# Two-layer transformer decoder with cross-attention, a recurrent mixer and expert layers

A Trainium2 kernel in Tile, and a series of changes to it. Each change is traced through the code, then its result is given.

The kernel loads its weights into a `const` pool (`heads1` into `setup`), folds the per-head projections of the second cross-attention into `m1` and `n1`, and then walks eight groups of four sequences, held as two [112, 128] token tiles. Each group passes through windowed self-attention, cross-attention over 1500 context rows, an expert layer, a recurrent mixer, a gated cross-attention and a second expert layer, and its rows are stored to `out`. TensorE does the products and transposes into eight PSUM banks, split as four `sc`, two `tr` and two `mm` slots; ScalarE, VectorE and GpSimd read or post-process the results, with GpSimd working on SBUF only. `attend_all` is a three-stage software pipeline: scores of tile t, values of tile t - 1 and output of tile t - 2. Tile inserts every semaphore and hands a slot on only after all accesses to the old tile are done.

## The inputs

The reference program's inputs, by name, type and shape:

~~~text
x: float32 [32, 56, 128]
ctx_1024: float32 [32, 1500, 128]
L0_attn_wq: float32 [128, 128]
L0_attn_bq: float32 [128]
L0_attn_wk: float32 [128, 128]
L0_attn_bk: float32 [128]
L0_attn_wv: float32 [128, 128]
L0_attn_bv: float32 [128]
L0_attn_wo: float32 [128, 128]
L0_attn_bo: float32 [128]
L0_xattn_Wk: float32 [128, 128]
L0_xattn_Wv: float32 [128, 128]
L0_xattn_bv: float32 [128]
L0_xattn_Wq: float32 [128, 128]
L0_xattn_bq: float32 [128]
L0_xattn_Wo: float32 [128, 128]
L0_xattn_bo: float32 [128]
L0_ffn_w_up: float32 [8, 512, 128]
L0_ffn_w_down: float32 [8, 128, 512]
L0_ffn_b_up: float32 [8, 512]
L0_ffn_b_down: float32 [8, 128]
L0_ffn_w_router: float32 [8, 128]
L1_attn_ln_g: float32 [128]
L1_attn_ln_b: float32 [128]
L1_attn_mix_w: float32 [128, 1, 3]
L1_attn_mix_b: float32 [128]
L1_attn_Wi: float32 [128, 128]
L1_attn_bi: float32 [128]
L1_attn_Wsin: float32 [128, 32]
L1_attn_bsin: float32 [32]
L1_attn_Wd: float32 [128, 32]
L1_attn_bd: float32 [32]
L1_attn_Wsel: float32 [128, 32]
L1_attn_bsel: float32 [32]
L1_attn_Wso: float32 [32, 128]
L1_attn_bso: float32 [128]
L1_attn_Wg: float32 [128, 128]
L1_attn_bg: float32 [128]
L1_attn_Wout: float32 [128, 128]
L1_attn_bout: float32 [128]
L1_xattn_ln_gamma: float32 [128]
L1_xattn_ln_beta: float32 [128]
L1_xattn_w_q: float32 [128, 1024]
L1_xattn_w_kv: float32 [128, 2048]
L1_xattn_w_out: float32 [1024, 128]
L1_xattn_b_out: float32 [128]
L1_xattn_gate: float32 [1]
L1_ffn_shared_gate: float32 [256, 128]
L1_ffn_shared_up: float32 [256, 128]
L1_ffn_shared_down: float32 [128, 256]
L1_ffn_gate_w: float32 [8, 128, 256]
L1_ffn_up_w: float32 [8, 128, 256]
L1_ffn_down_w: float32 [8, 256, 128]
L1_ffn_router_w: float32 [8, 128]
L1_ffn_routing_bias: float32 [8]
~~~

## The kernel

This version passes the check below.

~~~python
import math
from contextlib import ExitStack
import concourse.bass as bass
import concourse.tile as tile
from concourse import mybir
from concourse.masks import make_identity
from concourse._compat import with_exitstack
F32 = mybir.dt.float32
AF = mybir.ActivationFunctionType
ALU = mybir.AluOpType
AX = mybir.AxisListType
B, S, D, SK = 32, 56, 128, 1500
G = 4
NG = B // G
T = G * S
NJ = G // 2
TP = 2 * S
H0, DH0, WIN = 16, 8, 32
H1, DH1 = 16, 64
E = 8
U0, U1 = 512, 256
SD = 32
PK, CK = 125, 12
NS, CS = 3, 4
EPS = 1e-5
NEG = -1.0e30
SQ = [
    "wq0", "wk0", "wv0", "wo0", "xq0", "xk0", "xv0", "xo0", "wi1", "wg1", "wout1",
]
C_SIN = len(SQ) * D
C_DEC = C_SIN + SD
C_SEL = C_DEC + SD
C_R0 = C_SEL + SD
C_R1 = C_R0 + E
N_SQ = C_R1 + E
VEC = [
    "bq0", "bk0", "bv0", "xbq0", "xbv0", "lng1", "lnb1", "mixb1", "mw0", "mw1", "mw2",
    "bi1", "bg1", "bso1", "xg1", "xb1",
]
C_BUP = len(VEC)
N_VEC = C_BUP + E * U0 // D
SVEC = ["bsin1", "bdec1", "bsel1"]
ROW = ["bo0", "xbo0", "bout1", "xbo1"]
C_RB = len(ROW) * D
C_GATE = C_RB + E
N_ROW = C_GATE + 1
@with_exitstack
def decoder_kernel(
    ctx: ExitStack,
    tc: tile.TileContext,
    x: bass.AP,
    mem: bass.AP,
    sq_w: bass.AP,
    vecs: bass.AP,
    svecs: bass.AP,
    rows: bass.AP,
    wup0: bass.AP,
    wdn0: bass.AP,
    bdn0: bass.AP,
    wso1: bass.AP,
    heads1: bass.AP,
    shared1: bass.AP,
    gate1: bass.AP,
    up1: bass.AP,
    down1: bass.AP,
    out: bass.AP,
):
    nc = tc.nc
    PSUM = bass.MemoryType.PSUM
    P = 128
    const = ctx.enter_context(tc.tile_pool(name="const", bufs=1))
    p_sc = ctx.enter_context(tc.tile_pool(name="p_sc", bufs=4, space=PSUM))
    p_tr = ctx.enter_context(tc.tile_pool(name="p_tr", bufs=2, space=PSUM))
    p_mm = ctx.enter_context(tc.tile_pool(name="p_mm", bufs=2, space=PSUM))
    def bank(pool, tag):
        return pool.tile([P, 512], F32, tag=tag, name=tag)
    ident = const.tile([P, P], F32, name="ident")
    make_identity(nc, ident)
    vec = const.tile([P, N_VEC], F32, name="vec")
    nc.sync.dma_start(vec, vecs)
    sq = const.tile([P, N_SQ], F32, name="sq")
    for lo, hi in ((0, 4 * D), (4 * D, 8 * D), (8 * D, N_SQ)):
        nc.sync.dma_start(sq[:, lo:hi], sq_w[:, lo:hi])
    row = const.tile([P, N_ROW], F32, name="row")
    nc.sync.dma_start(row, rows.to_broadcast([P, N_ROW]))
    svec = const.tile([SD, len(SVEC)], F32, name="svec")
    nc.sync.dma_start(svec, svecs)
    wso = const.tile([SD, D], F32, name="wso")
    nc.sync.dma_start(wso, wso1)
    bdn = const.tile([E, D], F32, name="bdn")
    nc.sync.dma_start(bdn, bdn0)
    wup = const.tile([P, E * U0], F32, name="wup")
    wdn = const.tile([P, E * U0], F32, name="wdn")
    w_sh = const.tile([P, 3 * U1], F32, name="w_sh")
    w_g1 = const.tile([P, E * U1], F32, name="w_g1")
    w_u1 = const.tile([P, E * U1], F32, name="w_u1")
    w_d1 = const.tile([P, E * U1], F32, name="w_d1")
    m1 = const.tile([P, H1, D], F32, name="m1")
    n1 = const.tile([P, H1, D], F32, name="n1")
    def sqw(name):
        i = SQ.index(name)
        return sq[:, i * D : (i + 1) * D]
    def vcol(name):
        i = VEC.index(name)
        return vec[:, i : i + 1]
    def rowb(name):
        i = ROW.index(name)
        return row[:TP, i * D : (i + 1) * D]
    hmask = const.tile([P, H0], F32, name="hmask")
    nc.gpsimd.memset(hmask, 1.0)
    nc.gpsimd.affine_select(
        out=hmask, in_=hmask, compare_op=ALU.is_ge, fill=0.0, base=0,
        pattern=[[-DH0, H0]], channel_multiplier=1,
    )
    nc.gpsimd.affine_select(
        out=hmask, in_=hmask, compare_op=ALU.is_ge, fill=0.0, base=DH0 - 1,
        pattern=[[DH0, H0]], channel_multiplier=-1,
    )
    wmask = const.tile([TP, TP], F32, name="wmask")
    nc.gpsimd.memset(wmask, 0.0)
    for base, step, mult in ((WIN, -1, 1), (WIN, 1, -1)):
        nc.gpsimd.affine_select(
            out=wmask, in_=wmask, compare_op=ALU.is_ge, fill=NEG, base=base,
            pattern=[[step, TP]], channel_multiplier=mult,
        )
    nc.gpsimd.affine_select(
        out=wmask[:, :S], in_=wmask[:, :S], compare_op=ALU.is_ge, fill=NEG,
        base=S - 1, pattern=[[0, S]], channel_multiplier=-1,
    )
    nc.gpsimd.affine_select(
        out=wmask[:, S:], in_=wmask[:, S:], compare_op=ALU.is_ge, fill=NEG,
        base=-S, pattern=[[0, S]], channel_multiplier=1,
    )
    eid = const.tile([TP, NJ, E], F32, name="eid")
    nc.gpsimd.iota(
        eid, pattern=[[0, NJ], [1, E]], base=0, channel_multiplier=0,
        allow_small_or_imprecise_dtypes=True,
    )
    eid_far = const.tile([TP, NJ, E], F32, name="eid_far")
    nc.gpsimd.tensor_scalar(eid_far, eid, float(E), None, ALU.add)
    mhalf = const.tile([P, 1], F32, name="mhalf")
    nc.gpsimd.memset(mhalf, -0.5)
    tgate = const.tile([P, 1], F32, name="tgate")
    nc.scalar.activation(tgate, row[:, C_GATE : C_GATE + 1], AF.Tanh)
    gbias = const.tile([TP, D], F32, name="gbias")
    nc.gpsimd.tensor_scalar(gbias, rowb("xbo1"), tgate[:TP], None, ALU.mult)
    with tc.tile_pool(name="setup", bufs=1) as setup:
        hw = setup.tile([P, 4, H1 // 2, D], F32, name="hw")
        nc.gpsimd.dma_start(hw, heads1)
        nc.gpsimd.dma_start(wup, wup0)
        nc.gpsimd.dma_start(wdn, wdn0)
        for dst, a, b, sc in ((m1, 0, 1, DH1**-0.5), (n1, 2, 3, 1.0)):
            for q in range(2):
                for par in range(2):
                    ps = bank(p_mm, "mm")
                    r0 = par * DH1
                    for i in range(4):
                        nc.tensor.matmul(
                            ps[:, i * D : (i + 1) * D],
                            lhsT=hw[r0 : r0 + DH1, a, 4 * q + i, :],
                            rhs=hw[r0 : r0 + DH1, b, 4 * q + i, :],
                            start=True, stop=True,
                        )
                    nc.vector.tensor_scalar_mul(
                        dst[:, 8 * q + par : 8 * q + 8 : 2, :],
                        ps.rearrange("p (h d) -> p h d", h=4), sc,
                    )
    nc.gpsimd.dma_start(w_sh, shared1)
    nc.gpsimd.dma_start(w_g1, gate1)
    nc.gpsimd.dma_start(w_u1, up1)
    nc.gpsimd.dma_start(w_d1, down1)
    mempool = ctx.enter_context(tc.tile_pool(name="mem", bufs=G))
    big = ctx.enter_context(tc.tile_pool(name="big", bufs=4))
    wide = ctx.enter_context(tc.tile_pool(name="wide", bufs=7))
    tok = ctx.enter_context(tc.tile_pool(name="tok", bufs=8))
    hid = ctx.enter_context(tc.tile_pool(name="hid", bufs=2))
    one = ctx.enter_context(tc.tile_pool(name="one", bufs=1))
    two = ctx.enter_context(tc.tile_pool(name="two", bufs=2))
    tiny = ctx.enter_context(tc.tile_pool(name="tiny", bufs=4))
    def big_tile():
        return big.tile([P, H0 * TP], F32, tag="big", name="big")
    def wide_tile():
        return wide.tile([P, T], F32, tag="wide", name="wide")
    def tok_tile():
        return tok.tile([TP, D], F32, tag="tok", name="tok")
    def pair(t, j):
        return t[:, j * TP : (j + 1) * TP]
    def linear(lhsT, rhs, n, m=P):
        ps = bank(p_mm, "mm")
        nc.tensor.matmul(ps[:m, :n], lhsT=lhsT, rhs=rhs, start=True, stop=True)
        return ps[:m, :n]
    def affine(out, in_, bias, scale=1.0):
        nc.scalar.activation(out, in_, AF.Identity, bias=bias, scale=scale)
    def transposed(tiles):
        ps = bank(p_tr, "tr")
        for j, t in enumerate(tiles):
            nc.tensor.transpose(pair(ps, j), t, ident[:TP, :TP])
        return ps[:, :T]
    def to_features(tiles):
        t = wide_tile()
        nc.any.tensor_copy(t, transposed(tiles))
        return t
    def normalize(r):
        st = tiny.tile([TP, 6], F32, tag="st", name="st")
        nc.vector.bn_stats(st, r)
        mv = tiny.tile([TP, 2], F32, tag="mv", name="mv")
        nc.vector.bn_aggr(mv, st)
        rs = tiny.tile([TP, 1], F32, tag="rs", name="rs")
        nc.gpsimd.tensor_scalar(rs, mv[:, 1:2], EPS, None, ALU.add)
        nc.gpsimd.tensor_tensor(rs, rs, mhalf[:TP], ALU.pow)
        y = tok_tile()
        nc.vector.tensor_scalar(y, r, mv[:, 0:1], rs, ALU.subtract, ALU.mult)
        return y
    def plus(a, b):
        r = tok_tile()
        nc.vector.tensor_tensor(r, a, b, ALU.add)
        return r
    def ahead(a, b):
        r = tok_tile()
        nc.gpsimd.tensor_tensor(r, a, b, ALU.add)
        return r
    def self_attention(xs):
        xT = to_features(xs)
        qT, kT, oT = wide_tile(), wide_tile(), wide_tile()
        affine(qT, linear(sqw("wq0"), xT, T), vcol("bq0"))
        affine(kT, linear(sqw("wk0"), xT, T), vcol("bk0"))
        res = [ahead(t, rowb("bo0")) for t in xs]
        trs = []
        for j in range(NJ):
            v = two.tile([TP, D], F32, tag="v", name="v")
            nc.any.tensor_copy(v, linear(pair(xT, j), sqw("wv0"), D, TP))
            kb = big_tile()
            kb3 = kb.rearrange("p (h k) -> p h k", h=H0)
            nc.gpsimd.tensor_tensor(
                kb3,
                pair(kT, j).unsqueeze(1).to_broadcast([P, H0, TP]),
                hmask.unsqueeze(2).to_broadcast([P, H0, TP]),
                ALU.mult,
            )
            s = big_tile()
            s3 = s[:TP].rearrange("p (h k) -> p h k", h=H0)
            for i in range(4):
                ps = bank(p_sc, "sc")
                w = 4 * TP
                nc.tensor.matmul(
                    ps[:TP, :w], lhsT=pair(qT, j), rhs=kb[:, i * w : (i + 1) * w],
                    start=True, stop=True,
                )
                nc.vector.scalar_tensor_tensor(
                    s3[:, 4 * i : 4 * i + 4, :],
                    ps[:TP, :w].rearrange("p (h k) -> p h k", h=4),
                    DH0**-0.5,
                    wmask.unsqueeze(1).to_broadcast([TP, 4, TP]),
                    ALU.mult, ALU.add,
                )
            mx = tiny.tile([TP, H0], F32, tag="mx16", name="mx16")
            nc.vector.tensor_reduce(mx, s3, AX.X, ALU.max)
            nc.gpsimd.tensor_tensor(
                s3, s3, mx.unsqueeze(2).to_broadcast([TP, H0, TP]), ALU.subtract
            )
            nc.scalar.activation(s[:TP], s[:TP], AF.Exp)
            sm = tiny.tile([TP, H0], F32, tag="sm16", name="sm16")
            nc.vector.tensor_reduce(sm, s3, AX.X, ALU.add)
            nc.vector.reciprocal(sm, sm)
            st = big_tile()
            st3 = st[:TP].rearrange("p (h q) -> p h q", h=H0)
            for i in range(4):
                ps = bank(p_tr, "tr")
                for h in range(4):
                    nc.tensor.transpose(
                        ps[:TP, h * TP : (h + 1) * TP], s3[:, 4 * i + h, :], ident[:TP, :TP]
                    )
                nc.any.tensor_copy(st[:TP, i * 4 * TP : (i + 1) * 4 * TP], ps[:TP, : 4 * TP])
            po = bank(p_mm, "mm")
            for h in range(H0):
                c = slice(h * DH0, (h + 1) * DH0)
                nc.tensor.matmul(po[:TP, c], lhsT=st3[:, h, :], rhs=v[:, c], start=True, stop=True)
            o = two.tile([TP, D], F32, tag="o", name="o")
            nc.vector.tensor_tensor(
                o.rearrange("p (h d) -> p h d", h=H0),
                po[:TP, :D].rearrange("p (h d) -> p h d", h=H0),
                sm.unsqueeze(2).to_broadcast([TP, H0, DH0]),
                ALU.mult,
            )
            trs.append(o)
        affine(oT, transposed(trs), vcol("bv0"))
        return [
            normalize(plus(linear(pair(oT, j), sqw("wo0"), D, TP), res[j])) for j in range(NJ)
        ]
    def attend_scores(qT, n, mT):
        mx = tiny.tile([P, NS], F32, tag="mx", name="mx")
        banks = []
        w = CS * PK
        for k in range(NS):
            ps = bank(p_sc, "sc")
            nc.tensor.matmul(
                ps[:n, :w], lhsT=qT, rhs=mT[:, k * w : (k + 1) * w], start=True, stop=True
            )
            nc.vector.tensor_reduce(mx[:n, k : k + 1], ps[:n, :w], AX.X, ALU.max)
            banks.append(ps)
        nm = tiny.tile([P, 1], F32, tag="nm", name="nm")
        nc.vector.tensor_reduce(nm[:n], mx[:n], AX.X, ALU.max, negate=True)
        pr = big_tile()
        for k in range(NS):
            nc.scalar.activation(
                pr[:n, k * w : (k + 1) * w], banks[k][:n, :w], AF.Exp, bias=nm[:n]
            )
        return pr
    def attend_values(pr, n, mN):
        pt = big_tile()[:PK, : CK * P].rearrange("p (c q) -> p c q", c=CK)
        for k in range(NS):
            ps = bank(p_tr, "tr")
            ps3 = ps[:PK].rearrange("p (c q) -> p c q", c=CS)
            for c in range(CS):
                lo = (k * CS + c) * PK
                nc.tensor.transpose(ps3[:, c, :n], pr[:n, lo : lo + PK], ident[:n, :n])
            dst = pt[:, k * CS : (k + 1) * CS, :n]
            if k == 0:
                nc.scalar.copy(dst, ps3[:, :, :n])
            else:
                nc.vector.tensor_copy(dst, ps3[:, :, :n])
        po = bank(p_mm, "mm")
        for c in range(CK):
            nc.tensor.matmul(
                po[:n, : D + 1], lhsT=pt[:, c, :n], rhs=mN[:, c, :],
                start=(c == 0), stop=(c == CK - 1),
            )
        rz = tiny.tile([P, 1], F32, tag="rz", name="rz")
        nc.vector.reciprocal(rz[:n], po[:n, D : D + 1])
        o = two.tile([P, D], F32, tag="ao", name="ao")
        nc.scalar.activation(o[:n], po[:n, :D], AF.Copy, scale=rz[:n])
        return o
    def attend_out(o, n, dst):
        ps = bank(p_tr, "tr")
        nc.tensor.transpose(ps[:, :n], o[:n], ident[:n, :n])
        nc.vector.tensor_copy(dst, ps[:, :n])
    def attend_all(tiles, n):
        pr, o = {}, {}
        for t in range(len(tiles) + 2):
            if t < len(tiles):
                queries, (mT, _), _ = tiles[t]
                pr[t] = attend_scores(queries(), n, mT)
            if 0 <= t - 1 < len(tiles):
                o[t - 1] = attend_values(pr.pop(t - 1), n, tiles[t - 1][1][1])
            if 0 <= t - 2:
                attend_out(o.pop(t - 2), n, tiles[t - 2][2]())
    def load_context(b):
        mN = mempool.tile([PK, CK, D + 1], F32, tag="mN", name="mN")
        nc.gpsimd.memset(mN[:, :, D : D + 1], 1.0)
        nc.sync.dma_start(mN[:, :, :D], mem[b].rearrange("(p c) d -> p c d", p=PK))
        mT = mempool.tile([P, CK * PK], F32, tag="mT", name="mT")
        w = CS * PK
        for k in range(NS):
            ps = bank(p_tr, "tr")
            for c in range(CS):
                nc.tensor.transpose(
                    ps[:, c * PK : (c + 1) * PK], mN[:, k * CS + c, :D], ident[:PK, :PK]
                )
            nc.any.tensor_copy(mT[:, k * w : (k + 1) * w], ps[:, :w])
        return mT, mN
    def cross_attention_0(xs, mems):
        xT = to_features(xs)
        qp, qT, oT, vT = wide_tile(), wide_tile(), wide_tile(), wide_tile()
        affine(qp, linear(sqw("xq0"), xT, T), vcol("xbq0"))
        nc.scalar.mul(qT, linear(sqw("xk0"), qp, T), 1.0 / math.sqrt(D))
        res = [ahead(t, rowb("xbo0")) for t in xs]
        cols = [slice(b * S, (b + 1) * S) for b in range(G)]
        attend_all(
            [(lambda c=c: qT[:, c], m, lambda c=c: oT[:, c]) for c, m in zip(cols, mems)], S
        )
        affine(vT, linear(sqw("xv0"), oT, T), vcol("xbv0"))
        return [
            normalize(plus(linear(pair(vT, j), sqw("xo0"), D, TP), res[j])) for j in range(NJ)
        ]
    def top2(lg):
        def col(tag):
            return tiny.tile([TP, NJ], F32, tag=tag, name=tag, bufs=2)
        def all_(tag):
            return tiny.tile([TP, NJ, E], F32, tag=tag, name=tag, bufs=2)
        def wide_of(c):
            return c.unsqueeze(2).to_broadcast([TP, NJ, E])
        picks = []
        for n in range(2):
            m = col(f"m{n}")
            nc.vector.tensor_reduce(m, lg, AX.X, ALU.max)
            eq = all_("eq")
            nc.vector.tensor_tensor(eq, lg, wide_of(m), ALU.is_equal)
            nc.vector.scalar_tensor_tensor(eq, eq, -float(E), eid_far, ALU.mult, ALU.add)
            first = col("first")
            nc.vector.tensor_reduce(first, eq, AX.X, ALU.min)
            hot = all_(f"hot{n}")
            nc.vector.tensor_tensor(hot, eid, wide_of(first), ALU.is_equal)
            if n == 0:
                rest = all_("rest")
                nc.vector.scalar_tensor_tensor(rest, hot, NEG, lg, ALU.mult, ALU.add)
                lg = rest
            picks.append((m, hot))
        return picks
    def mix(picks, weights):
        w = tiny.tile([TP, NJ, E], F32, tag="wmix", name="wmix", bufs=2)
        t = tiny.tile([TP, NJ, E], F32, tag="wtmp", name="wtmp", bufs=2)
        for dst, (_, hot), p in zip((w, t), picks, weights):
            nc.vector.tensor_tensor(dst, hot, p.unsqueeze(2).to_broadcast([TP, NJ, E]), ALU.mult)
        nc.vector.tensor_tensor(w, w, t, ALU.add)
        return w
    def router(xT, c0):
        ps = bank(p_mm, "mm")
        for j in range(NJ):
            nc.tensor.matmul(
                ps[:TP, j * E : (j + 1) * E], lhsT=pair(xT, j), rhs=sq[:, c0 : c0 + E],
                start=True, stop=True,
            )
        return ps[:TP, : NJ * E].rearrange("p (j e) -> p j e", j=NJ)
    def down(hT, w, nu, j):
        ps = bank(p_mm, "mm")
        for u in range(nu):
            nc.tensor.matmul(
                ps[:TP, :D], lhsT=pair(hT[:, u, :], j), rhs=w[:, u * D : (u + 1) * D],
                start=(u == 0), stop=(u == nu - 1),
            )
        return ps[:TP, :D]
    def experts_0(xs):
        xT = to_features(xs)
        lg = tiny.tile([TP, NJ, E], F32, tag="lg", name="lg", bufs=2)
        nc.vector.tensor_copy(lg, router(xT, C_R0))
        picks = top2(lg)
        p1 = tiny.tile([TP, NJ], F32, tag="p1", name="p1", bufs=2)
        p2 = tiny.tile([TP, NJ], F32, tag="p2", name="p2", bufs=2)
        nc.vector.tensor_tensor(p2, picks[1][0], picks[0][0], ALU.subtract)
        nc.scalar.activation(p2, p2, AF.Exp)
        nc.vector.tensor_scalar_add(p1, p2, 1.0)
        nc.vector.reciprocal(p1, p1)
        nc.vector.tensor_tensor(p2, p2, p1, ALU.mult)
        w = mix(picks, (p1, p2))
        wT = two.tile([E, T], F32, tag="wT", name="wT")
        ps = bank(p_mm, "mm")
        for j in range(NJ):
            nc.tensor.matmul(
                pair(ps[:E], j), lhsT=w[:, j, :], rhs=ident[:TP, :TP], start=True, stop=True
            )
        nc.vector.tensor_copy(wT, ps[:E, :T])
        acc = [plus(linear(pair(wT, j), bdn, D, TP), xs[j]) for j in range(NJ)]
        nu = U0 // D
        for e in range(E):
            hT = hid.tile([P, nu, T], F32, tag="hT", name="hT")
            for u in range(nu):
                lo = e * U0 + u * D
                nc.scalar.activation(
                    hT[:, u, :],
                    linear(wup[:, lo : lo + D], xT, T),
                    AF.Gelu,
                    bias=vec[:, C_BUP + e * nu + u : C_BUP + e * nu + u + 1],
                )
            for j in range(NJ):
                nc.vector.scalar_tensor_tensor(
                    acc[j], down(hT, wdn[:, e * U0 : (e + 1) * U0], nu, j),
                    w[:, j, e : e + 1], acc[j], ALU.mult, ALU.add,
                )
        return [normalize(a) for a in acc]
    def recurrent_mixer(xs):
        res = []
        for t in xs:
            r = tok_tile()
            nc.vector.scalar_tensor_tensor(r, t, 2.0, rowb("bout1"), ALU.mult, ALU.add)
            res.append(r)
        hp = one.tile([P, G, S + 2], F32, tag="hp", name="hp")
        nc.gpsimd.memset(hp[:, :, 0 : S + 2 : S + 1], 0.0)
        ps = transposed([normalize(t) for t in xs])
        affine(
            hp[:, :, 1 : S + 1], ps.rearrange("p (b s) -> p b s", b=G),
            vcol("lnb1"), vcol("lng1"),
        )
        mT = wide_tile()
        m3 = mT.rearrange("p (b s) -> p b s", b=G)
        nc.vector.tensor_scalar(
            m3, hp[:, :, 0:S], vcol("mw0"), vcol("mixb1"), ALU.mult, ALU.add
        )
        for k in (1, 2):
            nc.vector.scalar_tensor_tensor(
                m3, hp[:, :, k : k + S], vcol(f"mw{k}"), m3, ALU.mult, ALU.add
            )
        u, g = wide_tile(), wide_tile()
        nc.scalar.activation(u, linear(sqw("wi1"), mT, T), AF.Tanh, bias=vcol("bi1"))
        nc.scalar.activation(g, linear(sqw("wg1"), mT, T), AF.Sigmoid, bias=vcol("bg1"))
        def state_in(c0, func, i):
            t = one.tile([SD, T], F32, tag=f"s{i}", name=f"s{i}")
            nc.scalar.activation(
                t, linear(sq[:, c0 : c0 + SD], mT, T, SD), func, bias=svec[:, i : i + 1]
            )
            return t
        xst = state_in(C_SIN, AF.Tanh, 0)
        dec = state_in(C_DEC, AF.Sigmoid, 1)
        sel = state_in(C_SEL, AF.Sigmoid, 2)
        new = one.tile([SD, T], F32, tag="new", name="new")
        nc.vector.tensor_scalar(new, dec, -1.0, 1.0, ALU.mult, ALU.add)
        nc.vector.tensor_tensor(new, new, xst, ALU.mult)
        nc.vector.memset(dec.rearrange("p (b s) -> p b s", b=G)[:, :, 0:1], 0.0)
        sta = one.tile([SD, T], F32, tag="sta", name="sta")
        nc.vector.tensor_tensor_scan(sta, dec, new, 0.0, ALU.mult, ALU.add)
        nc.vector.tensor_tensor(sta, sta, sel, ALU.mult)
        z = wide_tile()
        nc.vector.scalar_tensor_tensor(
            z, linear(wso, sta, T), vcol("bso1"), u, ALU.add, ALU.subtract
        )
        nc.vector.tensor_tensor(z, z, g, ALU.mult)
        nc.vector.tensor_tensor(z, z, u, ALU.add)
        return [
            normalize(plus(linear(pair(z, j), sqw("wout1"), D, TP), res[j])) for j in range(NJ)
        ]
    def cross_attention_1(xs, mems):
        res = [ahead(t, gbias) for t in xs]
        xT = wide_tile()
        affine(xT, transposed([normalize(t) for t in xs]), vcol("xb1"), vcol("xg1"))
        nq = H1 * S
        nt = nq // P
        qTs, oTs, outs = {}, {}, {}
        def make_queries(b):
            qT = two.tile([P, nq], F32, tag="qT", name="qT")
            w = nq // 2
            for half in range(2):
                ps = bank(p_mm, "mm")
                for h in range(H1 // 2):
                    nc.tensor.matmul(
                        ps[:, h * S : (h + 1) * S],
                        lhsT=m1[:, half * (H1 // 2) + h, :],
                        rhs=xT[:, b * S : (b + 1) * S],
                        start=True, stop=True,
                    )
                nc.any.tensor_copy(qT[:, half * w : (half + 1) * w], ps[:, :w])
            qTs[b] = qT
        def project(j):
            ps = bank(p_mm, "mm")
            for h in range(H1):
                nc.tensor.matmul(
                    ps[:, :TP], lhsT=n1[:, h, :], rhs=oTs[j][:, :, h * S : (h + 1) * S],
                    start=(h == 0), stop=(h == H1 - 1),
                )
            yT = two.tile([P, TP], F32, tag="yT", name="yT")
            nc.any.tensor_copy(yT, ps[:, :TP])
            ps = bank(p_tr, "tr")
            nc.tensor.transpose(ps[:TP, :D], yT, ident)
            r = tok_tile()
            nc.vector.scalar_tensor_tensor(
                r, ps[:TP, :D], tgate[:TP], res[j], ALU.mult, ALU.add
            )
            outs[j] = normalize(r)
        def queries(b, t):
            if t == 0 and b == 0:
                make_queries(0)
            if t == nt - 2 and b + 1 < G:
                make_queries(b + 1)
            return qTs[b][:, t * P : (t + 1) * P]
        def output(b, t):
            j, i = divmod(b, 2)
            if t == 0 and i == 0:
                if j > 0:
                    project(j - 1)
                oTs[j] = one.tile([P, 2, nq], F32, tag="oT", name="oT")
            return oTs[j][:, i, t * P : (t + 1) * P]
        attend_all(
            [
                (lambda b=b, t=t: queries(b, t), mems[b], lambda b=b, t=t: output(b, t))
                for b in range(G) for t in range(nt)
            ],
            P,
        )
        project(NJ - 1)
        return [outs[j] for j in range(NJ)]
    def experts_1(xs):
        xT = to_features(xs)
        lg = tiny.tile([TP, NJ, E], F32, tag="lg", name="lg", bufs=2)
        nc.vector.tensor_tensor(
            lg, router(xT, C_R1),
            row[:TP, C_RB : C_RB + E].unsqueeze(1).to_broadcast([TP, NJ, E]), ALU.add,
        )
        nc.scalar.activation(lg, lg, AF.Sigmoid)
        picks = top2(lg)
        p1 = tiny.tile([TP, NJ], F32, tag="p1", name="p1", bufs=2)
        p2 = tiny.tile([TP, NJ], F32, tag="p2", name="p2", bufs=2)
        nc.vector.tensor_tensor(p2, picks[0][0], picks[1][0], ALU.add)
        nc.vector.reciprocal(p2, p2)
        nc.vector.tensor_tensor(p1, picks[0][0], p2, ALU.mult)
        nc.vector.tensor_tensor(p2, picks[1][0], p2, ALU.mult)
        w = mix(picks, (p1, p2))
        nu = U1 // D
        def hidden(wg, wu):
            hT = hid.tile([P, U0 // D, T], F32, tag="hT", name="hT")[:, :nu, :]
            for u in range(nu):
                nc.scalar.activation(
                    hT[:, u, :], linear(wg[:, u * D : (u + 1) * D], xT, T), AF.Silu
                )
                nc.vector.tensor_tensor(
                    hT[:, u, :], hT[:, u, :], linear(wu[:, u * D : (u + 1) * D], xT, T), ALU.mult
                )
            return hT
        hT = hidden(w_sh[:, :U1], w_sh[:, U1 : 2 * U1])
        acc = [plus(down(hT, w_sh[:, 2 * U1 :], nu, j), xs[j]) for j in range(NJ)]
        for e in range(E):
            c = slice(e * U1, (e + 1) * U1)
            hT = hidden(w_g1[:, c], w_u1[:, c])
            for j in range(NJ):
                nc.vector.scalar_tensor_tensor(
                    acc[j], down(hT, w_d1[:, c], nu, j), w[:, j, e : e + 1], acc[j],
                    ALU.mult, ALU.add,
                )
        return [normalize(a) for a in acc]
    for g in range(NG):
        xs = []
        for j in range(NJ):
            t = tok_tile()
            nc.sync.dma_start(t, x[g * T + j * TP : g * T + (j + 1) * TP, :])
            xs.append(t)
        mems = [load_context(g * G + b) for b in range(G)]
        xs = self_attention(xs)
        xs = cross_attention_0(xs, mems)
        xs = experts_0(xs)
        xs = recurrent_mixer(xs)
        xs = cross_attention_1(xs, mems)
        xs = experts_1(xs)
        for j in range(NJ):
            nc.sync.dma_start(out[g * T + j * TP : g * T + (j + 1) * TP, :], xs[j])
def _packed(i):
    import numpy as np
    a = {k: np.asarray(v) for k, v in i.items()}
    f = np.float32
    def units(w):
        e, u, d = w.shape
        return w.reshape(e, u // D, D, d).transpose(2, 0, 1, 3).reshape(D, -1)
    def heads(w):
        return w.reshape(H1 // 2, 2 * DH1, D).transpose(1, 0, 2)
    sq = [
        a["L0_attn_wq"].T, a["L0_attn_wk"].T, a["L0_attn_wv"].T, a["L0_attn_wo"].T,
        a["L0_xattn_Wq"].T, a["L0_xattn_Wk"], a["L0_xattn_Wv"].T, a["L0_xattn_Wo"].T,
        a["L1_attn_Wi"], a["L1_attn_Wg"], a["L1_attn_Wout"],
        a["L1_attn_Wsin"], a["L1_attn_Wd"], a["L1_attn_Wsel"],
        a["L0_ffn_w_router"].T, a["L1_ffn_router_w"].T,
    ]
    mw = a["L1_attn_mix_w"]
    vec = [
        a["L0_attn_bq"], a["L0_attn_bk"], a["L0_attn_bv"], a["L0_xattn_bq"], a["L0_xattn_bv"],
        a["L1_attn_ln_g"], a["L1_attn_ln_b"], a["L1_attn_mix_b"],
        mw[:, 0, 0], mw[:, 0, 1], mw[:, 0, 2],
        a["L1_attn_bi"], a["L1_attn_bg"], a["L1_attn_bso"],
        a["L1_xattn_ln_gamma"], a["L1_xattn_ln_beta"],
    ]
    row = [
        a["L0_attn_bo"], a["L0_xattn_bo"], a["L1_attn_bout"], a["L1_xattn_b_out"],
        a["L1_ffn_routing_bias"], a["L1_xattn_gate"],
    ]
    kvT = a["L1_xattn_w_kv"].T
    inner = H1 * DH1
    packed = {
        "x": a["x"].reshape(B * S, D),
        "mem": a["ctx_1024"],
        "sq_w": np.concatenate(sq, 1),
        "vecs": np.concatenate(
            [np.stack(vec, 1), a["L0_ffn_b_up"].reshape(E * U0 // D, D).T], 1
        ),
        "svecs": np.stack([a["L1_attn_bsin"], a["L1_attn_bd"], a["L1_attn_bsel"]], 1),
        "rows": np.concatenate(row)[None, :],
        "wup0": a["L0_ffn_w_up"].transpose(2, 0, 1).reshape(D, -1),
        "wdn0": units(a["L0_ffn_w_down"].transpose(0, 2, 1)),
        "bdn0": a["L0_ffn_b_down"],
        "wso1": a["L1_attn_Wso"],
        "heads1": np.stack(
            [
                heads(a["L1_xattn_w_q"].T), heads(kvT[:inner]), heads(kvT[inner:]),
                heads(a["L1_xattn_w_out"]),
            ],
            1,
        ),
        "shared1": np.concatenate(
            [
                a["L1_ffn_shared_gate"].T, a["L1_ffn_shared_up"].T,
                units(a["L1_ffn_shared_down"].T[None]),
            ],
            1,
        ),
        "gate1": a["L1_ffn_gate_w"].transpose(1, 0, 2).reshape(D, -1),
        "up1": a["L1_ffn_up_w"].transpose(1, 0, 2).reshape(D, -1),
        "down1": units(a["L1_ffn_down_w"]),
    }
    for k, v in packed.items():
        assert v.dtype == f, k
    return {k: np.ascontiguousarray(v) for k, v in packed.items()}
def kernel(**inputs):
    import concourse.bacc as _bacc
    from concourse.bass_utils import run_bass_kernel_spmd as _run
    nc = _bacc.Bacc("TRN2", target_bir_lowering=False, num_devices=1)
    arrays, args = {}, []
    for name, a in _packed(inputs).items():
        arrays[f"in_{name}_dram"] = a
        args.append(nc.dram_tensor(f"in_{name}_dram", a.shape, F32, kind="ExternalInput").ap())
    args.append(nc.dram_tensor("out_0_dram", (B * S, D), F32, kind="ExternalOutput").ap())
    with tile.TileContext(nc) as tc:
        decoder_kernel(tc, *args)
    r = _run(nc, [arrays], core_ids=[0])
    return r.results[0]["out_0_dram"].reshape(B, S, D)
~~~

## The check

Each version is built for the chip and then run in the instruction-level simulator with its race detector on. The run must end, and the outputs must be finite and agree with the reference within bounds. A version can fail by a data race (a PSUM bank conflict among them), a semaphore race, a deadlock, NaN or inf, wrong values, a read of memory that it has not written, or a refusal by the build. The simulator fills memory that was never written with NaN and refuses most reads of bytes that still belong to an earlier tile. Tile gives a tile its slot at its first write; tiles of one tag take their slots in the order in which the code first writes them, while other ready work may be reordered; a deadlock over slots is found when the kernel is built.

## Change 1, to the kernel above

~~~diff
--- before.py
+++ after.py
@@ -610,15 +610,26 @@
             t = tok_tile()
             nc.sync.dma_start(t, x[g * T + j * TP : g * T + (j + 1) * TP, :])
             xs.append(t)
-        mems = [load_context(g * G + b) for b in range(G)]
-        xs = self_attention(xs)
+        yield from self_attention(xs, ys)
+    def contexts(g):
+        return [load_context(g * G + b) for b in range(G)]
+    xs = []
+    for _ in first(0, xs):
+        pass
+    mems = contexts(0)
+    for g in range(NG):
         xs = cross_attention_0(xs, mems)
         xs = experts_0(xs)
         xs = recurrent_mixer(xs)
-        xs = cross_attention_1(xs, mems)
-        xs = experts_1(xs)
+        following = []
+        filler = first(g + 1, following) if g + 1 < NG else iter(())
+        xs = cross_attention_1(xs, mems, filler)
+        if g + 1 < NG:
+            mems = contexts(g + 1)
+        ys = experts_1(xs)
         for j in range(NJ):
-            nc.sync.dma_start(out[g * T + j * TP : g * T + (j + 1) * TP, :], xs[j])
+            nc.sync.dma_start(out[g * T + j * TP : g * T + (j + 1) * TP, :], ys[j])
+        xs = following
 def _packed(i):
     import numpy as np
     a = {k: np.asarray(v) for k, v in i.items()}
~~~

The change rewrites the main loop so the next group's self-attention is driven as a generator passed to `cross_attention_1`, with context loads moved to `contexts`. Two things are to be checked: whether `first`, `self_attention(xs, ys)` and `cross_attention_1(xs, mems, filler)` match definitions present in the file, and whether `decoder_kernel`, with `yield from` where it stands, runs its body when called and writes `out`.

`decoder_kernel` defines `def self_attention(xs):` with one parameter and `def cross_attention_1(xs, mems):` with two, while the new lines pass two and three arguments. No function `first` is defined in the file (`top2` has only a local variable of that name), and `ys` is assigned only after `experts_1`. None of the calls matches, but each mismatch is an error only when its line runs.

The line `yield from self_attention(xs, ys)` stands directly in the first `for g in range(NG):` of `decoder_kernel`, not inside a nested `def`. That makes `decoder_kernel` itself a generator function. Calling one builds a generator object, and the body starts only at a `next`. `kernel` has the bare statement `decoder_kernel(tc, *args)` and iterates nothing.

So no pool is opened, no instruction is traced, and the mismatched calls are never reached. The store `nc.sync.dma_start(out[g * T + j * TP : g * T + (j + 1) * TP, :], ys[j])` does not exist in the program. All 32 × 56 × 128 elements of `out` stay unwritten and hold NaN.

Verdict: it produces NaN or inf.

Result: the version produced NaN or inf.

~~~text
output 0 (32, 56, 128): relative error nan (under 2e-2 is asked for); farthest at (0, 0, 0): nan for 0.4495062232017517; 229376 of 229376 elements are not finite
~~~

## Change 2, to the kernel above

~~~diff
--- before.py
+++ after.py
@@ -185,8 +185,8 @@
         return tok.tile([TP, D], F32, tag="tok", name="tok")
     def pair(t, j):
         return t[:, j * TP : (j + 1) * TP]
-    def linear(lhsT, rhs, n, m=P):
-        ps = bank(p_mm, "mm")
+    def linear(lhsT, rhs, n, m=P, pool=p_mm, tag="mm"):
+        ps = bank(pool, tag)
         nc.tensor.matmul(ps[:m, :n], lhsT=lhsT, rhs=rhs, start=True, stop=True)
         return ps[:m, :n]
     def affine(out, in_, bias, scale=1.0):
@@ -447,7 +447,7 @@
                 lo = e * U0 + u * D
                 nc.scalar.activation(
                     hT[:, u, :],
-                    linear(wup[:, lo : lo + D], xT, T),
+                    linear(wup[:, lo : lo + D], xT, T, P, p_sc, "sc"),
                     AF.Gelu,
                     bias=vec[:, C_BUP + e * nu + u : C_BUP + e * nu + u + 1],
                 )
@@ -587,10 +587,10 @@
             hT = hid.tile([P, U0 // D, T], F32, tag="hT", name="hT")[:, :nu, :]
             for u in range(nu):
                 nc.scalar.activation(
-                    hT[:, u, :], linear(wg[:, u * D : (u + 1) * D], xT, T), AF.Silu
+                    hT[:, u, :], linear(wg[:, u * D : (u + 1) * D], xT, T, P, p_sc, "sc"), AF.Silu
                 )
                 nc.vector.tensor_tensor(
-                    hT[:, u, :], hT[:, u, :], linear(wu[:, u * D : (u + 1) * D], xT, T), ALU.mult
+                    hT[:, u, :], hT[:, u, :], linear(wu[:, u * D : (u + 1) * D], xT, T, P, p_sc, "sc"), ALU.mult
                 )
             return hT
         hT = hidden(w_sh[:, :U1], w_sh[:, U1 : 2 * U1])
@@ -604,21 +604,27 @@
                     ALU.mult, ALU.add,
                 )
         return [normalize(a) for a in acc]
-    for g in range(NG):
+    def begin(g):
         xs = []
         for j in range(NJ):
             t = tok_tile()
             nc.sync.dma_start(t, x[g * T + j * TP : g * T + (j + 1) * TP, :])
             xs.append(t)
         mems = [load_context(g * G + b) for b in range(G)]
-        xs = self_attention(xs)
+        return self_attention(xs), mems
+    xs, mems = begin(0)
+    for g in range(NG):
         xs = cross_attention_0(xs, mems)
         xs = experts_0(xs)
         xs = recurrent_mixer(xs)
         xs = cross_attention_1(xs, mems)
-        xs = experts_1(xs)
+        if g + 1 < NG:
+            following, mems = begin(g + 1)
+        ys = experts_1(xs)
         for j in range(NJ):
-            nc.sync.dma_start(out[g * T + j * TP : g * T + (j + 1) * TP, :], xs[j])
+            nc.sync.dma_start(out[g * T + j * TP : g * T + (j + 1) * TP, :], ys[j])
+        if g + 1 < NG:
+            xs = following
 def _packed(i):
     import numpy as np
     a = {k: np.asarray(v) for k, v in i.items()}
~~~

The change moves the expert hidden products to `p_sc` banks and issues the next group's loads and self-attention through `begin` before the current group's `experts_1`. Two things are to be checked: whether eight `tok` slots suffice while `following` stays live across `experts_1`, and whether the next group's `mN` and `mT` tiles take slots only after `cross_attention_1` has finished reading the old ones.

`cross_attention_1` leaves two `tok` tiles. `begin` writes two input tiles and two `res` tiles, making six at most. The transposes of `to_features` and the `ahead` adds are the inputs' last readers, so four remain. Each `plus` and `normalize` pair then lifts the count to five, and `begin` ends with two old tiles and two of `following`. `experts_1` adds two `acc` tiles, again six at most; the old two end there, and `ys` replaces `acc` at no more than six. In code order at most six of eight slots are taken, so the earliest unscheduled instruction always finds a slot, with `following` live throughout.

`mN` and `mT` have four slots each, all held by the current group. Their last readers, the matmuls with `rhs=mN[:, c, :]` and `rhs=mT[:, k * w : (k + 1) * w]`, are traced inside `cross_attention_1`, before `begin(g + 1)`. Tile releases a slot after all accesses to its tile, so the memset and DMA of the next `mN` and the copy into the next `mT` wait for those reads. `experts_1` reads no context, so rebinding `mems` early loses nothing.

Verdict: it passes the check.

Result: the version passed the check.

## Change 3, on top of change 2

~~~diff
--- before.py
+++ after.py
@@ -170,15 +170,16 @@
     nc.gpsimd.dma_start(w_u1, up1)
     nc.gpsimd.dma_start(w_d1, down1)
     mempool = ctx.enter_context(tc.tile_pool(name="mem", bufs=G))
-    big = ctx.enter_context(tc.tile_pool(name="big", bufs=4))
+    big = ctx.enter_context(tc.tile_pool(name="big", bufs=5))
     wide = ctx.enter_context(tc.tile_pool(name="wide", bufs=7))
-    tok = ctx.enter_context(tc.tile_pool(name="tok", bufs=8))
-    hid = ctx.enter_context(tc.tile_pool(name="hid", bufs=2))
+    tok = ctx.enter_context(tc.tile_pool(name="tok", bufs=12))
     one = ctx.enter_context(tc.tile_pool(name="one", bufs=1))
     two = ctx.enter_context(tc.tile_pool(name="two", bufs=2))
     tiny = ctx.enter_context(tc.tile_pool(name="tiny", bufs=4))
     def big_tile():
         return big.tile([P, H0 * TP], F32, tag="big", name="big")
+    def hidden_tile(nu):
+        return big_tile()[:, : nu * T].rearrange("p (u t) -> p u t", u=nu)
     def wide_tile():
         return wide.tile([P, T], F32, tag="wide", name="wide")
     def tok_tile():
@@ -219,7 +220,7 @@
         r = tok_tile()
         nc.gpsimd.tensor_tensor(r, a, b, ALU.add)
         return r
-    def self_attention(xs):
+    def self_attention(xs, ys):
         xT = to_features(xs)
         qT, kT, oT = wide_tile(), wide_tile(), wide_tile()
         affine(qT, linear(sqw("wq0"), xT, T), vcol("bq0"))
@@ -271,6 +272,8 @@
                         ps[:TP, h * TP : (h + 1) * TP], s3[:, 4 * i + h, :], ident[:TP, :TP]
                     )
                 nc.any.tensor_copy(st[:TP, i * 4 * TP : (i + 1) * 4 * TP], ps[:TP, : 4 * TP])
+                if i % 2:
+                    yield
             po = bank(p_mm, "mm")
             for h in range(H0):
                 c = slice(h * DH0, (h + 1) * DH0)
@@ -283,10 +286,11 @@
                 ALU.mult,
             )
             trs.append(o)
+            yield
         affine(oT, transposed(trs), vcol("bv0"))
-        return [
-            normalize(plus(linear(pair(oT, j), sqw("wo0"), D, TP), res[j])) for j in range(NJ)
-        ]
+        yield
+        for j in range(NJ):
+            ys.append(normalize(plus(linear(pair(oT, j), sqw("wo0"), D, TP), res[j])))
     def attend_scores(qT, n, mT):
         mx = tiny.tile([P, NS], F32, tag="mx", name="mx")
         banks = []
@@ -334,7 +338,7 @@
         ps = bank(p_tr, "tr")
         nc.tensor.transpose(ps[:, :n], o[:n], ident[:n, :n])
         nc.vector.tensor_copy(dst, ps[:, :n])
-    def attend_all(tiles, n):
+    def attend_all(tiles, n, filler=iter(())):
         pr, o = {}, {}
         for t in range(len(tiles) + 2):
             if t < len(tiles):
@@ -344,6 +348,7 @@
                 o[t - 1] = attend_values(pr.pop(t - 1), n, tiles[t - 1][1][1])
             if 0 <= t - 2:
                 attend_out(o.pop(t - 2), n, tiles[t - 2][2]())
+            next(filler, None)
     def load_context(b):
         mN = mempool.tile([PK, CK, D + 1], F32, tag="mN", name="mN")
         nc.gpsimd.memset(mN[:, :, D : D + 1], 1.0)
@@ -432,7 +437,7 @@
         nc.vector.reciprocal(p1, p1)
         nc.vector.tensor_tensor(p2, p2, p1, ALU.mult)
         w = mix(picks, (p1, p2))
-        wT = two.tile([E, T], F32, tag="wT", name="wT")
+        wT = two.tile([E, T], F32, tag="wT", name="wT", bufs=1)
         ps = bank(p_mm, "mm")
         for j in range(NJ):
             nc.tensor.matmul(
@@ -442,7 +447,7 @@
         acc = [plus(linear(pair(wT, j), bdn, D, TP), xs[j]) for j in range(NJ)]
         nu = U0 // D
         for e in range(E):
-            hT = hid.tile([P, nu, T], F32, tag="hT", name="hT")
+            hT = hidden_tile(nu)
             for u in range(nu):
                 lo = e * U0 + u * D
                 nc.scalar.activation(
@@ -495,7 +500,7 @@
         nc.vector.tensor_scalar(new, dec, -1.0, 1.0, ALU.mult, ALU.add)
         nc.vector.tensor_tensor(new, new, xst, ALU.mult)
         nc.vector.memset(dec.rearrange("p (b s) -> p b s", b=G)[:, :, 0:1], 0.0)
-        sta = one.tile([SD, T], F32, tag="sta", name="sta")
+        sta = xst
         nc.vector.tensor_tensor_scan(sta, dec, new, 0.0, ALU.mult, ALU.add)
         nc.vector.tensor_tensor(sta, sta, sel, ALU.mult)
         z = wide_tile()
@@ -507,7 +512,7 @@
         return [
             normalize(plus(linear(pair(z, j), sqw("wout1"), D, TP), res[j])) for j in range(NJ)
         ]
-    def cross_attention_1(xs, mems):
+    def cross_attention_1(xs, mems, filler):
         res = [ahead(t, gbias) for t in xs]
         xT = wide_tile()
         affine(xT, transposed([normalize(t) for t in xs]), vcol("xb1"), vcol("xg1"))
@@ -563,7 +568,10 @@
                 for b in range(G) for t in range(nt)
             ],
             P,
+            filler,
         )
+        for _ in filler:
+            pass
         project(NJ - 1)
         return [outs[j] for j in range(NJ)]
     def experts_1(xs):
@@ -584,7 +592,7 @@
         w = mix(picks, (p1, p2))
         nu = U1 // D
         def hidden(wg, wu):
-            hT = hid.tile([P, U0 // D, T], F32, tag="hT", name="hT")[:, :nu, :]
+            hT = hidden_tile(nu)
             for u in range(nu):
                 nc.scalar.activation(
                     hT[:, u, :], linear(wg[:, u * D : (u + 1) * D], xT, T, P, p_sc, "sc"), AF.Silu
@@ -604,27 +612,32 @@
                     ALU.mult, ALU.add,
                 )
         return [normalize(a) for a in acc]
-    def begin(g):
+    def first(g, ys):
         xs = []
         for j in range(NJ):
             t = tok_tile()
             nc.sync.dma_start(t, x[g * T + j * TP : g * T + (j + 1) * TP, :])
             xs.append(t)
-        mems = [load_context(g * G + b) for b in range(G)]
-        return self_attention(xs), mems
-    xs, mems = begin(0)
+        yield from self_attention(xs, ys)
+    def contexts(g):
+        return [load_context(g * G + b) for b in range(G)]
+    xs = []
+    for _ in first(0, xs):
+        pass
+    mems = contexts(0)
     for g in range(NG):
         xs = cross_attention_0(xs, mems)
         xs = experts_0(xs)
         xs = recurrent_mixer(xs)
-        xs = cross_attention_1(xs, mems)
+        following = []
+        filler = first(g + 1, following) if g + 1 < NG else iter(())
+        xs = cross_attention_1(xs, mems, filler)
         if g + 1 < NG:
-            following, mems = begin(g + 1)
+            mems = contexts(g + 1)
         ys = experts_1(xs)
         for j in range(NJ):
             nc.sync.dma_start(out[g * T + j * TP : g * T + (j + 1) * TP, :], ys[j])
-        if g + 1 < NG:
-            xs = following
+        xs = following
 def _packed(i):
     import numpy as np
     a = {k: np.asarray(v) for k, v in i.items()}
~~~

The change interleaves the next group's self-attention, as a generator, into `cross_attention_1`, puts expert hidden tiles in `big`, and resizes or merges several buffers. Two things are to be checked: whether five `big` slots cover the `pr`, `pt`, `s` and `st` tiles live across each `yield`, and whether the pools, with `tok` at twelve and `sta` sharing `xst`, fit in SBUF.

At the `yield` under `if i % 2:` with i = 1, `kb` has had its fourth score product, and the generator holds `s` and `st`. At i = 3 `s` has had its last transpose and only `st` is held; after `trs.append(o)` none is. `next(filler, None)` closes an iteration of `attend_all`, where one `pr` waits. The next iteration writes a second `pr` and then `pt`, which makes 2 + 2 + 1 = 5 tiles for five slots. The older `pr` and `pt` end before the generator resumes. `hidden_tile` needs one slot at a time, with no generator suspended, since `for _ in filler:` drains it.

Padded to 32 bytes, the pools take `const` 87,968, `mem` 48,896, `big` 35,840, `wide` 6,272, `tok` 6,144, `one` 11,680, `two` 12,032 and `tiny` 2,496. The sum is 211,328 of about 212,800 bytes. With `sta = xst`, the scan overwrites `xst` only after `nc.vector.tensor_tensor(new, new, xst, ALU.mult)`, its last reader, and Tile tracks that write-after-read.

Verdict: it passes the check.

Result: the version passed the check.

## Change 4, on top of change 2

~~~diff
--- before.py
+++ after.py
@@ -447,7 +447,7 @@
                 lo = e * U0 + u * D
                 nc.scalar.activation(
                     hT[:, u, :],
-                    linear(wup[:, lo : lo + D], xT, T, P, p_sc, "sc"),
+                    linear(wup[:, lo : lo + D], xT, T),
                     AF.Gelu,
                     bias=vec[:, C_BUP + e * nu + u : C_BUP + e * nu + u + 1],
                 )
@@ -587,10 +587,10 @@
             hT = hid.tile([P, U0 // D, T], F32, tag="hT", name="hT")[:, :nu, :]
             for u in range(nu):
                 nc.scalar.activation(
-                    hT[:, u, :], linear(wg[:, u * D : (u + 1) * D], xT, T, P, p_sc, "sc"), AF.Silu
+                    hT[:, u, :], linear(wg[:, u * D : (u + 1) * D], xT, T), AF.Silu
                 )
                 nc.vector.tensor_tensor(
-                    hT[:, u, :], hT[:, u, :], linear(wu[:, u * D : (u + 1) * D], xT, T, P, p_sc, "sc"), ALU.mult
+                    hT[:, u, :], hT[:, u, :], linear(wu[:, u * D : (u + 1) * D], xT, T), ALU.mult
                 )
             return hT
         hT = hidden(w_sh[:, :U1], w_sh[:, U1 : 2 * U1])
~~~

The change returns the hidden-layer products of both expert stages from the `sc` banks to the `mm` banks, keeping the early call of `begin`. Two things are to be checked: whether the two `mm` slots can always be released in first-write order among `linear`, `down` and the next group's self-attention, and whether each `mm` bank's activation or multiply finishes reading before the bank is rewritten.

In `hidden`, the first `linear` bank is read by the `AF.Silu` activation and the second by the multiply, each, in code order, before the next `mm` bank is written. In `experts_0` the `AF.Gelu` activation does the same. `down` accumulates its products into one bank, read by one vector operation. `begin` is called whole before `experts_1`, and inside it each `linear` bank goes to `affine`, a copy or `plus`, while `po` goes to one multiply. So in code order at most one `mm` bank of two is live at any time, and the earliest unscheduled instruction always finds a free slot.

Each tile of `bank` is [P, 512] F32, one whole 2 KiB bank. A slot is released only after all accesses to its tile, so the matmul that first writes the next tile there waits for the activation or multiply on the old one. By the Trainium skill's page "PSUM — Partial Sum Buffer", a first matmul clears written bits over its whole bank; no second group shares that bank, so an open `down` sum keeps its bits.

Verdict: it passes the check.

Result: the version passed the check.

## Change 5, on top of change 3

~~~diff
--- before.py
+++ after.py
@@ -227,6 +227,7 @@
         affine(kT, linear(sqw("wk0"), xT, T), vcol("bk0"))
         res = [ahead(t, rowb("bo0")) for t in xs]
         trs = []
+        yield
         for j in range(NJ):
             v = two.tile([TP, D], F32, tag="v", name="v")
             nc.any.tensor_copy(v, linear(pair(xT, j), sqw("wv0"), D, TP))
@@ -254,6 +255,8 @@
                     wmask.unsqueeze(1).to_broadcast([TP, 4, TP]),
                     ALU.mult, ALU.add,
                 )
+                if i % 2:
+                    yield
             mx = tiny.tile([TP, H0], F32, tag="mx16", name="mx16")
             nc.vector.tensor_reduce(mx, s3, AX.X, ALU.max)
             nc.gpsimd.tensor_tensor(
@@ -263,6 +266,7 @@
             sm = tiny.tile([TP, H0], F32, tag="sm16", name="sm16")
             nc.vector.tensor_reduce(sm, s3, AX.X, ALU.add)
             nc.vector.reciprocal(sm, sm)
+            yield
             st = big_tile()
             st3 = st[:TP].rearrange("p (h q) -> p h q", h=H0)
             for i in range(4):
~~~

The change adds yields to `self_attention` before its pair loop, within the score loop and after the softmax sums. Two things are to be checked: whether five `big` slots cover `kb`, `s` and the `pr` and `pt` tiles that `attend_all` allocates between the new yields, and whether the four `sc` slots serve the score banks of both attentions in the interleaved first-write order.

At the first new `yield` the generator holds no `big` tile. In the score loop at i = 1 it holds `kb` and `s`; at i = 3 `kb` has had its last product and `s` alone stays, as after the sums. At the older yields it holds `s` and `st`, then `st`, then none. The count is therefore two at most. `attend_all` brings one waiting `pr`, a new `pr` and `pt`, three at most, and releases the old `pr` and `pt` before it calls `next(filler, None)`. Two and three fill the five slots exactly, and no sixth tile is written while five live.

`attend_scores` writes three `sc` banks and holds them until the three `AF.Exp` activations, all inside one call. The self-attention score loop writes one bank and reads it with `scalar_tensor_tensor` before the next, and no new `yield` stands between that write and that read. No `sc` bank is live across a `yield`, so at most three of four are live in code order, and the earliest unscheduled instruction always finds its slot.

Verdict: it passes the check.

Result: the version passed the check.

## Change 6, on top of change 3

~~~diff
--- before.py
+++ after.py
@@ -227,6 +227,7 @@
         affine(kT, linear(sqw("wk0"), xT, T), vcol("bk0"))
         res = [ahead(t, rowb("bo0")) for t in xs]
         trs = []
+        yield
         for j in range(NJ):
             v = two.tile([TP, D], F32, tag="v", name="v")
             nc.any.tensor_copy(v, linear(pair(xT, j), sqw("wv0"), D, TP))
@@ -254,6 +255,8 @@
                     wmask.unsqueeze(1).to_broadcast([TP, 4, TP]),
                     ALU.mult, ALU.add,
                 )
+                if i % 2:
+                    yield
             mx = tiny.tile([TP, H0], F32, tag="mx16", name="mx16")
             nc.vector.tensor_reduce(mx, s3, AX.X, ALU.max)
             nc.gpsimd.tensor_tensor(
@@ -263,6 +266,7 @@
             sm = tiny.tile([TP, H0], F32, tag="sm16", name="sm16")
             nc.vector.tensor_reduce(sm, s3, AX.X, ALU.add)
             nc.vector.reciprocal(sm, sm)
+            yield
             st = big_tile()
             st3 = st[:TP].rearrange("p (h q) -> p h q", h=H0)
             for i in range(4):
@@ -437,7 +441,7 @@
         nc.vector.reciprocal(p1, p1)
         nc.vector.tensor_tensor(p2, p2, p1, ALU.mult)
         w = mix(picks, (p1, p2))
-        wT = two.tile([E, T], F32, tag="wT", name="wT", bufs=1)
+        wT = two.tile([E, T], F32, tag="wT", name="wT")
         ps = bank(p_mm, "mm")
         for j in range(NJ):
             nc.tensor.matmul(
~~~

The change adds yields around the score and softmax parts of `self_attention` and gives `wT` the two slots of its pool again. Two things are to be checked: whether the second `wT` slot fits in SBUF beside the other open pools, and whether the `big` tiles held across the new yields leave slots for the `pr` and `pt` tiles of `attend_all`.

`wT` is [E, T] in F32, 224 × 4 = 896 bytes per partition, so a second slot adds 896. Padded to 32 bytes, the pools are `const` 87,968, `mem` 48,896, `big` 5 × 7,168 = 35,840, `wide` 6,272, `tok` 6,144, `one` 11,680, `two` 12,928 and `tiny` 2,496. The sum is 212,224. Usable space, 224 KiB less 16 KiB of descriptor scratch, is about 212,800 bytes, and `setup` has closed before `mem` opens, so the second slot fits.

Across the new yields the generator keeps few `big` tiles: none before the pair loop, `kb` and `s` after score i = 1, `s` alone after score i = 3 and after `nc.vector.reciprocal(sm, sm)`. The older yields keep `s` and `st`, then `st`, then none. While it is suspended with two, an iteration of `attend_all` has its waiting `pr`, writes another `pr` and then `pt`. These five tiles have five slots. `attend_values` ends the older `pr` and `pt` before the generator resumes and writes again, so every first write finds a slot.

Verdict: it passes the check.

Result: the version passed the check.

## Change 7, on top of change 3

~~~diff
--- before.py
+++ after.py
@@ -170,9 +170,10 @@
     nc.gpsimd.dma_start(w_u1, up1)
     nc.gpsimd.dma_start(w_d1, down1)
     mempool = ctx.enter_context(tc.tile_pool(name="mem", bufs=G))
-    big = ctx.enter_context(tc.tile_pool(name="big", bufs=5))
+    big = ctx.enter_context(tc.tile_pool(name="big", bufs=4))
     wide = ctx.enter_context(tc.tile_pool(name="wide", bufs=7))
     tok = ctx.enter_context(tc.tile_pool(name="tok", bufs=12))
+    hid = ctx.enter_context(tc.tile_pool(name="hid", bufs=2))
     one = ctx.enter_context(tc.tile_pool(name="one", bufs=1))
     two = ctx.enter_context(tc.tile_pool(name="two", bufs=2))
     tiny = ctx.enter_context(tc.tile_pool(name="tiny", bufs=4))
@@ -227,6 +228,7 @@
         affine(kT, linear(sqw("wk0"), xT, T), vcol("bk0"))
         res = [ahead(t, rowb("bo0")) for t in xs]
         trs = []
+        yield
         for j in range(NJ):
             v = two.tile([TP, D], F32, tag="v", name="v")
             nc.any.tensor_copy(v, linear(pair(xT, j), sqw("wv0"), D, TP))
@@ -254,6 +256,8 @@
                     wmask.unsqueeze(1).to_broadcast([TP, 4, TP]),
                     ALU.mult, ALU.add,
                 )
+                if i % 2:
+                    yield
             mx = tiny.tile([TP, H0], F32, tag="mx16", name="mx16")
             nc.vector.tensor_reduce(mx, s3, AX.X, ALU.max)
             nc.gpsimd.tensor_tensor(
@@ -263,6 +267,7 @@
             sm = tiny.tile([TP, H0], F32, tag="sm16", name="sm16")
             nc.vector.tensor_reduce(sm, s3, AX.X, ALU.add)
             nc.vector.reciprocal(sm, sm)
+            yield
             st = big_tile()
             st3 = st[:TP].rearrange("p (h q) -> p h q", h=H0)
             for i in range(4):
~~~

The change cuts `big` from five slots to four, declares a `hid` pool again, and adds yields around the score and softmax parts of `self_attention`. Two things are to be checked: whether the `hid` pool holds any tile that would otherwise come from `big`, and whether four `big` slots cover `kb`, `s`, `st`, `pr` and `pt` tiles live together across the yields.

`hidden_tile` still returns a slice of `big_tile()`, and no line takes a tile from `hid`. The pool stays empty, and `big` has four slots for everything.

An iteration of `attend_all` has a waiting `pr`, writes a newer `pr`, then `pt`. While the generator holds `kb` and `s` after score i = 1, `pt` must wait, but the two remaining score products need only `sc` slots and free `kb`. After the copies into `st` with i = 1 the generator holds `s` and `st`, so with both `pr` tiles all four slots are taken.

Now the transposes k = 0 and k = 1 of `attend_values` fill both `tr` slots, and their readers are the copies into `pt`, which has no slot. The k = 2 transposes wait for `tr`, so the older `pr` is not released. The last transposes of `s` use `tr` banks that follow k = 2 in first-write order; `st` needs the products after them; the newer `pr` needs the next `attend_values`. With `big` at 4 of 4 and `tr` at 2 of 2, each waits on the other.

Verdict: it deadlocks.

Result: the version deadlocked.

~~~text
DeadlockException: Deadlock detected!
Tile mN_3026 (needed by I-3027, InstMemset from kernel.py::359) is waiting for a slot of tag 'mN' (without tag= or offset=, a tile's tag is its name) of pool 'mem' (bufs=4); all of that tag's slots are held by mN_398, mN_420, mN_442, mN_464.
Tile hp_6793 (needed by I-6794, InstMemset from kernel.py::477) is waiting for a slot of tag 'hp' (without tag= or offset=, a tile's tag is its name) of pool 'one' (bufs=1); all of that tag's slots are held by hp_3912.
Tile tr_1510 (needed by I-1511, InstMatmult from kernel.py::325) is waiting for a slot of tag 'tr' (without tag= or offset=, a tile's tag is its name) of pool 'p_tr' (bufs=2); all of that tag's slots are held by tr_1498, tr_1504.
[cut]
~~~
